# A change to a kernel

A Trainium2 kernel in Tile for eight cores. Each change is traced through the code before it is run; then its result is given, and at the end why.

## The reference

~~~python
import numpy as np
import jax
import jax.numpy as jnp
def _softmax(x, axis=-1):
    return jax.nn.softmax(x, axis=axis)
def _gelu(x):
    return jax.nn.gelu(x, approximate=True)
def _silu(x):
    return jax.nn.silu(x)
def _sigmoid(x):
    return jax.nn.sigmoid(x)
def _layernorm(x, axis=-1, eps=1e-05):
    m = jnp.mean(x, axis=axis, keepdims=True)
    v = jnp.var(x, axis=axis, keepdims=True)
    return (x - m) / jnp.sqrt(v + eps)
def _scatter_add(tgt, idx, src, axis=0):
    return tgt.at[idx].add(src)
def _segment_sum(src, seg, n):
    return jax.ops.segment_sum(src, seg, n)
kernel_name = 'mk_xattn_ffn_d1_seqx_r4_953d0d'
def setup_float32(seed: int=0):
    np.random.seed(seed)
    _w = jnp.asarray
    def _rec_inputs():
        import jax
        import jax.numpy as jnp
        _rk = jax.random.key(0)
        x = 7.22e-05 + 1 * jax.random.normal(jax.random.fold_in(_rk, 1), (16, 256, 256), jnp.float32)
        _lenS = 256 - jax.random.randint(jax.random.fold_in(_rk, 7), (16,), 0, max(1, 256 // 4) + 1, jnp.int32)
        _lenS2 = 256 - jax.random.randint(jax.random.fold_in(_rk, 8), (16,), 0, max(1, 256 // 4) + 1, jnp.int32)
        fside_BxSxS_0 = 4.13588e-05 + 0.999923 * jax.random.normal(jax.random.fold_in(_rk, 11), (16, 256, 256), jnp.float32)
        _ctx_1024P = jax.random.normal(jax.random.fold_in(_rk, 12), (16, 16, 256), jnp.float32)
        _ctx_1024c = jax.random.dirichlet(jax.random.fold_in(_rk, 512), 0.3 * jnp.ones((16,), jnp.float32), (16, 256))
        _ctx_1024t = jnp.einsum('bsk,bkd->bsd', _ctx_1024c, _ctx_1024P)
        _ctx_1024t = _ctx_1024t * jax.lax.rsqrt(jnp.mean(jnp.square(_ctx_1024t)) + 1e-12) * 0.953939
        ctx_1024 = -0.000761806 + 0.999296 * (_ctx_1024t + 0.3 * jax.random.normal(jax.random.fold_in(_rk, 612), (16, 256, 256), jnp.float32))
        return (x, fside_BxSxS_0, ctx_1024)
    x, fside_BxSxS_0, ctx_1024 = _rec_inputs()
    def _L0_xattn_setup():
        import jax, jax.numpy as jnp
        import numpy as np
        DIM = 256
        HEADS = 16
        HEAD_DIM = DIM // HEADS
        B, N1, N2, SLOTS = (8, 256, 256, 64)
        key = jax.random.key(0)
        ks = jax.random.split(key, 12)
        s = 1.0 / np.sqrt(DIM)
        return {'x1': jax.random.normal(ks[0], (B, N1, DIM), dtype=jnp.float32), 'x2': jax.random.normal(ks[1], (B, N2, DIM), dtype=jnp.float32), 'memory_k': jax.random.normal(ks[2], (B, SLOTS, DIM), dtype=jnp.float32), 'memory_v': jax.random.normal(ks[3], (B, SLOTS, DIM), dtype=jnp.float32), 'Wq': jax.random.normal(ks[4], (DIM, DIM), dtype=jnp.float32) * s, 'bq': jnp.zeros((DIM,), dtype=jnp.float32), 'Wk': jax.random.normal(ks[5], (DIM, DIM), dtype=jnp.float32) * s, 'bk': jnp.zeros((DIM,), dtype=jnp.float32), 'Wv': jax.random.normal(ks[6], (DIM, DIM), dtype=jnp.float32) * s, 'bv': jnp.zeros((DIM,), dtype=jnp.float32), 'Wp': jax.random.normal(ks[7], (DIM, DIM), dtype=jnp.float32) * s, 'bp': jnp.zeros((DIM,), dtype=jnp.float32)}
    _L0_xattn_all = _L0_xattn_setup()
    _L0_xattn_in = {k: v for k, v in _L0_xattn_all.items() if k in ('Wq', 'bq', 'Wk', 'bk', 'Wv', 'bv', 'Wp', 'bp')}
    del _L0_xattn_all
    def _L0_ffn_setup():
        import jax, jax.numpy as jnp
        import numpy as np
        B, S, H = (2, 256, 256)
        E, F = (8, 1024)
        GATE_TEMP = 0.1
        key = jax.random.key(0)
        ks = jax.random.split(key, 6)
        s_h = 1.0 / np.sqrt(H)
        s_f = 1.0 / np.sqrt(F)
        return {'hidden_states': jax.random.normal(ks[0], (B, S, H), dtype=jnp.float32), 'w_router': jax.random.normal(ks[1], (H, E), dtype=jnp.float32) * s_h, 'w_gating': jax.random.normal(ks[2], (H, E), dtype=jnp.float32) * s_h, 'w_gate': jax.random.normal(ks[3], (E, H, F), dtype=jnp.float32) * s_h, 'w_up': jax.random.normal(ks[4], (E, H, F), dtype=jnp.float32) * s_h, 'w_down': jax.random.normal(ks[5], (E, F, H), dtype=jnp.float32) * s_f}
    _L0_ffn_all = _L0_ffn_setup()
    _L0_ffn_in = {k: v for k, v in _L0_ffn_all.items() if k in ('w_router', 'w_gating', 'w_gate', 'w_up', 'w_down')}
    del _L0_ffn_all
    return {'x': x, 'fside_BxSxS_0': fside_BxSxS_0, 'ctx_1024': ctx_1024, 'L0_xattn_Wq': _L0_xattn_in['Wq'], 'L0_xattn_bq': _L0_xattn_in['bq'], 'L0_xattn_Wk': _L0_xattn_in['Wk'], 'L0_xattn_bk': _L0_xattn_in['bk'], 'L0_xattn_Wv': _L0_xattn_in['Wv'], 'L0_xattn_bv': _L0_xattn_in['bv'], 'L0_xattn_Wp': _L0_xattn_in['Wp'], 'L0_xattn_bp': _L0_xattn_in['bp'], 'L0_ffn_w_router': _L0_ffn_in['w_router'], 'L0_ffn_w_gating': _L0_ffn_in['w_gating'], 'L0_ffn_w_gate': _L0_ffn_in['w_gate'], 'L0_ffn_w_up': _L0_ffn_in['w_up'], 'L0_ffn_w_down': _L0_ffn_in['w_down']}
def reference_float32(x, fside_BxSxS_0, ctx_1024, L0_xattn_Wq, L0_xattn_bq, L0_xattn_Wk, L0_xattn_bk, L0_xattn_Wv, L0_xattn_bv, L0_xattn_Wp, L0_xattn_bp, L0_ffn_w_router, L0_ffn_w_gating, L0_ffn_w_gate, L0_ffn_w_up, L0_ffn_w_down):
    import jax
    import jax.numpy as jnp
    def _L0_xattn_ref(x1, x2, memory_k, memory_v, Wq, bq, Wk, bk, Wv, bv, Wp, bp):
        import jax, jax.numpy as jnp
        import numpy as np
        DIM = 256
        HEADS = 16
        HEAD_DIM = DIM // HEADS
        B, N1, N2, SLOTS = (8, 256, 256, 64)
        Bn, Nq, C = x1.shape
        H, D = (HEADS, HEAD_DIM)
        scale = D ** (-0.5)
        q = (x1 @ Wq + bq).reshape(Bn, Nq, H, D).transpose(0, 2, 1, 3)
        k = x2 @ Wk + bk
        v = x2 @ Wv + bv
        k = jnp.concatenate([k, memory_k], axis=1)
        v = jnp.concatenate([v, memory_v], axis=1)
        Nkv = k.shape[1]
        k = k.reshape(Bn, Nkv, H, D).transpose(0, 2, 1, 3)
        v = v.reshape(Bn, Nkv, H, D).transpose(0, 2, 1, 3)
        attn = jnp.einsum('bhqd,bhkd->bhqk', q, k) * scale
        attn = jax.nn.softmax(attn, axis=-1)
        out = jnp.einsum('bhqk,bhkd->bhqd', attn, v)
        out = out.transpose(0, 2, 1, 3).reshape(Bn, Nq, C)
        return out @ Wp + bp
    def _L0_ffn_ref(hidden_states, w_router, w_gating, w_gate, w_up, w_down):
        import jax, jax.numpy as jnp
        import numpy as np
        B, S, H = (2, 256, 256)
        E, F = (8, 1024)
        GATE_TEMP = 0.1
        x = hidden_states
        router_probs = jax.nn.softmax(jnp.einsum('bsh,he->bse', x, w_router), axis=-1)
        gate_weights = jax.nn.softmax(jnp.einsum('bsh,he->bse', x, w_gating) / GATE_TEMP, axis=-1)
        g = jnp.einsum('bsh,ehf->ebsf', x, w_gate)
        u = jnp.einsum('bsh,ehf->ebsf', x, w_up)
        h = jax.nn.silu(g) * u
        expert_out = jnp.einsum('ebsf,efh->ebsh', h, w_down)
        cw = router_probs * gate_weights
        cw = cw / (jnp.sum(cw, axis=-1, keepdims=True) + 1e-09)
        out = jnp.einsum('ebsh,bse->bsh', expert_out, cw)
        return out
    x = x + _L0_xattn_ref(_layernorm(x, axis=-1), fside_BxSxS_0, ctx_1024, ctx_1024, L0_xattn_Wq, L0_xattn_bq, L0_xattn_Wk, L0_xattn_bk, L0_xattn_Wv, L0_xattn_bv, L0_xattn_Wp, L0_xattn_bp)
    x = x + _L0_ffn_ref(_layernorm(x, axis=-1), L0_ffn_w_router, L0_ffn_w_gating, L0_ffn_w_gate, L0_ffn_w_up, L0_ffn_w_down)
    return x
_drawn_inputs = setup_float32
def setup_float32(seed=0):
    import zlib
    import numpy as np
    out = dict(_drawn_inputs(seed))
    spreads = {'L0_xattn_bq': (0.0, 0.271),
     'L0_xattn_bk': (0.0, 0.394),
     'L0_xattn_bv': (0.0, 0.1),
     'L0_xattn_bp': (0.0, 0.1)}
    factors = {}
    for name, (base, spread) in spreads.items():
        noise = np.random.default_rng([zlib.crc32(name.encode()), seed]).standard_normal(out[name].shape)
        drawn = base * np.exp(spread * noise) if base else spread * noise
        out[name] = jnp.asarray(drawn.astype(out[name].dtype))
    for name, factor in factors.items():
        out[name] = (out[name] * factor).astype(out[name].dtype)
    return out
def setup_inputs():
    return {k: jnp.asarray(v).astype(jnp.bfloat16) for k, v in setup_float32(0).items()}
def reference(**inputs):
    out = reference_float32(**{k: v.astype(jnp.float32) for k, v in inputs.items()})
    return jax.tree.map(lambda v: v.astype(jnp.bfloat16), out)
~~~

## The kernel

This version passes the check below.

~~~python
import ml_dtypes
import numpy as np
import concourse.bass as bass
from concourse import mybir
BF = mybir.dt.bfloat16
F32 = mybir.dt.float32
ACT = mybir.ActivationFunctionType
ALU = mybir.AluOpType
AX = mybir.AxisListType
ENG = mybir.EngineType
NB = 2
NE = 8
C = 256
FF = 1024
SUM_LO, SUM_HI = 1e-12, 1e12
def input_shard_spec():
    s = (("core_a", "core_b", "hbm"), None, None)
    return {"x": s, "fside_BxSxS_0": s, "ctx_1024": s}
def kernel(tc, ins, outs):
    nc = tc.nc
    x, fs, cx = ins["x"], ins["fside_BxSxS_0"], ins["ctx_1024"]
    out = outs[0]
    const_np = np.eye(128, dtype=np.float32)
    const_dr = nc.inline_tensor(const_np.astype(ml_dtypes.bfloat16), name="const_tab")
    with (
        tc.sbuf_pool(name="const", bufs=1) as cp,
        tc.sbuf_pool(name="wts", bufs=1) as wp,
        tc.sbuf_pool(name="acts", bufs=2) as ap,
        tc.sbuf_pool(name="pt", bufs=2) as ptp,
        tc.sbuf_pool(name="work", bufs=3) as kp,
        tc.sbuf_pool(name="hp", bufs=3) as hp,
        tc.psum_pool(name="ps_gu", bufs=3) as ps_gu,
        tc.psum_pool(name="ps_sc", bufs=4) as ps_sc,
        tc.psum_pool(name="ps_o", bufs=1) as ps_o,
        tc.manual_schedule(engines={ENG.PE, ENG.Activation, ENG.DVE, ENG.Pool}),
    ):
        def bank(shape, dt=F32):
            return ps_gu.tile(shape, dt, name="gu")
        def sbank(shape, dt=F32):
            return ps_sc.tile(shape, dt, name="sc")
        xin, fin, cin = [], [], []
        for b in range(NB):
            xin.append(ap.tile([128, 2, C], BF, name="xin"))
            fin.append(ap.tile([128, 2, C], BF, name="fin"))
            cin.append(ap.tile([128, 2, C], BF, name="cin"))
        const = cp.tile([128, 128], BF, name="const")
        ident = const[:]
        def ldx(eng, dst, src, b):
            eng.dma_start(out=dst[:], in_=src[b].rearrange("(p t) c -> p t c", t=2))
        wraw = {n: cp.tile([128, 2, C], BF, name="raw" + n) for n in ("Wk", "Wq", "Wv")}
        def ldw(eng, n):
            eng.dma_start(out=wraw[n][:], in_=ins["L0_xattn_" + n][:, :].rearrange("(p k) n -> p k n", k=2))
        brow = cp.tile([1, 2, C], BF, name="brow")
        bvB = cp.tile([128, C], BF, name="bvB")
        bpB = cp.tile([128, C], BF, name="bpB")
        wpp = cp.tile([128, 2, C], BF, name="wpp")
        wrt = cp.tile([128, 2, 16], BF, name="wrt")
        wg, wu, wd = [], [], []
        def lde(e):
            g = wp.tile([128, 2, FF], BF, name=f"wg{e}")
            u = wp.tile([128, 2, FF], BF, name=f"wu{e}")
            d = wp.tile([128, 8, C], BF, name=f"wd{e}")
            nc.sync.dma_start(out=g[:], in_=ins["L0_ffn_w_gate"][e].rearrange("(p k) f -> p k f", k=2))
            nc.sync.dma_start(out=u[:], in_=ins["L0_ffn_w_up"][e].rearrange("(p k) f -> p k f", k=2))
            nc.sync.dma_start(out=d[:], in_=ins["L0_ffn_w_down"][e].rearrange("(t p) n -> p t n", p=128))
            wg.append(g); wu.append(u); wd.append(d)
        def zero(eng, t):
            eng.memset(t.bitcast(F32), 0.0)
        one1 = cp.tile([1, 1], BF, name="one1")
        ones = cp.tile([128, 128], BF, name="ones")
        bpad = cp.tile([1, 2, 4, 4, 32], BF, name="bpad")
        mhalf = cp.tile([128, 2], F32, name="mhalf")
        bcol = cp.tile([128, 8], F32, name="bcol")
        wpad = {n: cp.tile([128, 2, 16, 32], BF, name="pad" + n) for n in ("Wk", "Wq")}
        VA = [ap.tile([128, 4, 16, 32], BF, name="va") for _ in range(NB)]
        rsum = cp.tile([128, 4, 4, 4], F32, name="rsum")
        xb = [cp.tile([128, 2, C], F32, name=f"xb{b}") for b in range(NB)]
        nc.gpsimd.dma_start(out=brow[:, 1, :], in_=ins["L0_xattn_bk"][:].unsqueeze(0))
        nc.gpsimd.dma_start(out=brow[:, 0, :], in_=ins["L0_xattn_bq"][:].unsqueeze(0))
        xv = x[0].rearrange("(p t) c -> p t c", t=2)
        nc.sync.dma_start(out=xin[0][:, 0, :], in_=xv[:, 0, :])
        ldx(nc.scalar, fin[0], fs, 0)
        nc.sync.dma_start(out=const[:], in_=const_dr[:, :])
        ldw(nc.scalar, "Wk")
        ldw(nc.sync, "Wq")
        nc.sync.dma_start(out=xin[0][:, 1, :], in_=xv[:, 1, :])
        ldx(nc.sync, cin[0], cx, 0)
        ldw(nc.sync, "Wv")
        nc.sync.dma_start(out=bvB[:], in_=ins["L0_xattn_bv"][:].unsqueeze(0).broadcast_to([128, C]))
        lde(0)
        ldx(nc.sync, xin[1], x, 1)
        ldx(nc.sync, fin[1], fs, 1)
        ldx(nc.sync, cin[1], cx, 1)
        nc.vector.memset(ones[:], 1.0)
        zero(nc.vector, bpad[:])
        nc.vector.memset(bpad[:, 1, :, :, 16:17], 1.0)
        nc.vector.memset(one1[:], 1.0)
        zero(nc.vector, wpad["Wk"][:])
        zero(nc.vector, wpad["Wq"][:])
        zero(nc.gpsimd, VA[0][:, 2:4])
        nc.gpsimd.memset(VA[0][:, 2:4, :, 16:17], 1.0)
        nc.gpsimd.memset(mhalf[:], -0.5)
        def pool_va():
            zero(nc.gpsimd, VA[0][:, 0:2])
            nc.gpsimd.memset(VA[0][:, 0:2, :, 16:17], 1.0)
        def pool_late():
            zero(nc.gpsimd, VA[1][:])
            nc.gpsimd.memset(VA[1][:, :, :, 16:17], 1.0)
            nc.sync.dma_start(out=wpp[:], in_=ins["L0_xattn_Wp"][:, :].rearrange("(i p) n -> p i n", i=2))
            nc.sync.dma_start(out=bpB[:], in_=ins["L0_xattn_bp"][:].unsqueeze(0).broadcast_to([128, C]))
            nc.sync.dma_start(out=wrt[:, :, 0:8], in_=ins["L0_ffn_w_router"][:, :].rearrange("(p k) n -> p k n", k=2))
            nc.sync.dma_start(out=wrt[:, :, 8:16], in_=ins["L0_ffn_w_gating"][:, :].rearrange("(p k) n -> p k n", k=2))
            for e in range(1, NE):
                lde(e)
        late = []
        def run_late():
            while late:
                late.pop(0)()
        def heads(ap2):
            return ap2.rearrange("p (h d) -> p h d", d=16)
        def pr(ap3):
            return ap3.rearrange("p j r -> p (j r)")
        def cp_eng(eng, o, i):
            if eng is nc.scalar:
                eng.copy(o, i)
            else:
                eng.tensor_copy(o, i)
        def bias_a():
            bps = ps_o.tile([128, 8], F32, name="po")
            for i in (1, 0):
                nc.vector.tensor_copy(bpad[:, i, :, :, 0:16], brow[:, i, :].rearrange("p (g j d) -> p g j d", g=4, j=4))
                for g in range(4):
                    nc.tensor.matmul(bps[:, i * 4 + g:i * 4 + g + 1], lhsT=pr(bpad[:, i, g, :, :]),
                                     rhs=one1[:], start=True, stop=True)
            return bps
        def bias_b(bps):
            nc.vector.tensor_copy(bcol[:], bps[:])
        def ln_ops(src, eng=nc.gpsimd):
            st = kp.tile([128, 6], F32, name="ln_st")
            mv = kp.tile([128, 2], F32, name="ln_mv")
            rs = kp.tile([128, 1], F32, name="ln_rs")
            return (mv, rs), [
                lambda: nc.vector.bn_stats(st[:], src()),
                lambda: nc.vector.bn_aggr(mv[:], st[:]),
                lambda: eng.tensor_scalar(rs[:], mv[:, 1:2], 1e-5, None, op0=ALU.add),
                lambda: nc.gpsimd.tensor_tensor(rs[:], rs[:], mhalf[:, 0:1], op=ALU.pow),
            ]
        def ln_a(src):
            st, ops = ln_ops(lambda: src, nc.vector)
            for fn in ops:
                fn()
            return st
        def ln_b(eng, dst, src, mv, rs):
            eng.tensor_scalar(dst, src, mv[:, 0:1], rs[:], op0=ALU.subtract, op1=ALU.mult)
        def tr_in(src, tp):
            for k in range(2):
                nc.tensor.transpose(tp[:, k, :], src.rearrange("p (c k) -> p k c", k=2)[:, k, :], ident)
        QT, KT = {}, {}
        class Prep:
            def __init__(self, b):
                self.b = b
                QT[b] = ap.tile([128, 4, 256], BF, name="qt")
                KT[b] = ap.tile([128, 4, 512], BF, name="kt")
                self.fT = ap.tile([128, 2, 256], BF, name="fT")
                self.x1 = ap.tile([128, 2, C], BF, name="x1")
                self.xT = ap.tile([128, 2, 256], BF, name="x1T")
                self.st = {}
                self.pm = bank
            def f_t(self, eng):
                tp = self.pm([128, 2, 2, 128], BF)
                for t in range(2):
                    tr_in(fin[self.b][:, t, :], tp[:, t])
                for k in range(2):
                    cp_eng(eng, self.fT[:, k, :].rearrange("p (t q) -> p t q", t=2), tp[:, :, k, :])
            def ln1(self, t):
                self.st[t] = ln_a(xin[self.b][:, t, :])
            def ln1_ops(self, t):
                self.st[t], ops = ln_ops(lambda: xin[self.b][:, t, :])
                return ops
            def ln2(self, t, eng):
                ln_b(eng, self.x1[:, t, :], xin[self.b][:, t, :], *self.st[t])
            def x_t(self, t, eng):
                tp = self.pm([128, 2, 128], BF)
                tr_in(self.x1[:, t, :], tp)
                cp_eng(eng, self.xT[:, :, t * 128:(t + 1) * 128], tp[:])
            def ctx_v(self, eng):
                for t in range(2):
                    cp_eng(eng, VA[self.b][:, 2 + t, :, 0:16], heads(cin[self.b][:, t, :]))
            def ctx_k(self, gp, n, eng):
                tp = self.pm([128, n, 2, 128], BF)
                for i in range(n):
                    for t in range(2):
                        nc.tensor.transpose(tp[:, i, t, :], pr(VA[self.b][:, 2 + t, 4 * (gp + i):4 * (gp + i) + 4, :]), ident)
                cp_eng(eng, KT[self.b][:, gp:gp + n, 256:512], tp[:].rearrange("p g t q -> p g (t q)"))
            def k(self, g, eng):
                p = self.pm([128, 256])
                for k in range(2):
                    nc.tensor.matmul(p[:], lhsT=pr(wpad["Wk"][:, k, 4 * g:4 * g + 4, :]), rhs=self.fT[:, k, :],
                                     start=(k == 0), stop=(k == 1))
                if eng is nc.scalar:
                    eng.activation(KT[self.b][:, g, 0:256], p[:], ACT.Identity, bias=bcol[:, 4 + g:5 + g])
                else:
                    eng.tensor_scalar(KT[self.b][:, g, 0:256], p[:], bcol[:, 4 + g:5 + g], None, op0=ALU.add)
            def q(self, t, g0, n):
                p = self.pm([128, n, 128])
                for i in range(n):
                    for k in range(2):
                        nc.tensor.matmul(p[:, i, :], lhsT=pr(wpad["Wq"][:, k, 4 * (g0 + i):4 * (g0 + i) + 4, :]),
                                         rhs=self.xT[:, k, t * 128:(t + 1) * 128], start=(k == 0), stop=(k == 1))
                nc.vector.tensor_tensor(QT[self.b][:, g0:g0 + n, t * 128:(t + 1) * 128], p[:],
                                        bcol[:, g0:g0 + n].unsqueeze(2).broadcast_to([128, n, 128]), op=ALU.add)
            def v(self, t):
                pv = self.pm([128, C])
                for k in range(2):
                    nc.tensor.matmul(pv[:], lhsT=self.fT[:, k, t * 128:(t + 1) * 128], rhs=wraw["Wv"][:, k, :],
                                     start=(k == 0), stop=(k == 1))
                nc.vector.tensor_tensor(VA[self.b][:, t, :, 0:16], heads(pv[:]), heads(bvB[:]), op=ALU.add)
        class Unit:
            def __init__(self, b, t):
                self.b, self.t, self.u = b, t, 2 * b + t
                self.ts = slice(t * 128, (t + 1) * 128)
                self.pt, self.s = {}, {}
                self.on = None
                self.pm = sbank
            def scores(self, g, js=(0, 1, 2, 3)):
                qt, kt = QT[self.b], KT[self.b]
                if g not in self.pt:
                    self.pt[g] = ptp.tile([128, 4, 4, 128], BF, name="pt")
                for j in js:
                    self.s[j] = sbank([128, 512])
                for kk in range(4):
                    for j in js:
                        r = slice(32 * j, 32 * j + 32)
                        nc.tensor.matmul(self.s[j][:, kk * 128:(kk + 1) * 128], lhsT=kt[r, g, kk * 128:(kk + 1) * 128],
                                         rhs=qt[r, g, self.ts], start=True, stop=True)
            def exp(self, g, j):
                nc.scalar.activation(self.pt[g][:, j, :, :].rearrange("p k q -> p (k q)"), self.s[j][:], ACT.Exp, scale=0.25)
            def maxsub(self, g):
                qt, kt = QT[self.b], KT[self.b]
                mx = kp.tile([128, 4, 32], BF, name="rc")
                nc.vector.memset(mx[:], 0.0)
                for j in range(4):
                    r = slice(32 * j, 32 * j + 32)
                    s = sbank([128, 512])
                    nc.tensor.matmul(s[:], lhsT=qt[r, g, self.ts], rhs=kt[r, g, :], start=True, stop=True)
                    nc.vector.tensor_reduce(mx[:, j, 16:17], s[:], axis=AX.X, op=ALU.max, negate=True)
                mt = self.pm([128, 128])
                nc.tensor.matmul(mt[:], lhsT=pr(mx[:]), rhs=ident, start=True, stop=True)
                nc.vector.tensor_tensor(qt[:, g, self.ts], qt[:, g, self.ts], mt[:], op=ALU.add)
            def pv(self, g):
                po = self.pm([128, 4, 32])
                for j in range(4):
                    for kk in range(4):
                        nc.tensor.matmul(po[:, j, 0:17], lhsT=self.pt[g][:, j, kk, :],
                                         rhs=VA[self.b][:, kk, 4 * g + j, 0:17], start=(kk == 0), stop=(kk == 3))
                def fin():
                    if self.on is None:
                        self.on = ap.tile([128, 16, 16], BF, name="on")
                        self.onT = ap.tile([128, 2, 128], BF, name="onT")
                    rc = rsum[:, self.u, g, :]
                    nc.vector.reciprocal(rc, po[:, :, 16])
                    nc.vector.tensor_tensor(self.on[:, 4 * g:4 * g + 4, :], po[:, :, 0:16],
                                            rc.unsqueeze(2).broadcast_to([128, 4, 16]), op=ALU.mult)
                late.append(fin)
            def tr(self, i):
                tp = self.pm([128, 128], BF)
                nc.tensor.transpose(tp[:], self.on[:, 8 * i:8 * i + 8, :].rearrange("p h d -> p (h d)"), ident)
                late.append(lambda: nc.vector.tensor_copy(self.onT[:, i, :], tp[:]))
            def oproj(self, ks=(0, 1)):
                if ks[0] == 0:
                    self.pp = self.pm([128, C])
                pp = self.pp
                for k in ks:
                    nc.tensor.matmul(pp[:], lhsT=self.onT[:, k, :], rhs=wpp[:, k, :], start=(k == 0), stop=(k == 1))
                if ks[-1] != 1:
                    return
                def fin():
                    self.xr = hp.tile([128, C], F32, name="xr")
                    nc.vector.tensor_tensor(self.xr[:], pp[:], xb[self.b][:, self.t, :], op=ALU.add)
                late.append(fin)
            def ln2_ops(self, eng=nc.gpsimd):
                self.st, ops = ln_ops(lambda: self.xr[:], eng)
                return ops
            def ln2(self):
                self.x2 = kp.tile([128, C], BF, name="x2")
                ln_b(nc.vector, self.x2[:], self.xr[:], *self.st)
            def x2t(self):
                tp = self.pm([128, 2, 128], BF)
                tr_in(self.x2[:], tp)
                def fin():
                    self.xnT = hp.tile([128, 2, 128], BF, name="xnT")
                    nc.vector.tensor_copy(self.xnT[:], tp[:])
                late.append(fin)
            def router1(self):
                lg = self.pm([128, 16])
                for k in range(2):
                    nc.tensor.matmul(lg[:], lhsT=self.xnT[:, k, :], rhs=wrt[:, k, :], start=(k == 0), stop=(k == 1))
                def fin():
                    self.l4 = kp.tile([128, 2, 8], F32, name="l4")
                    self.m4 = kp.tile([128, 2], F32, name="m4")
                    self.lgv = lg[:].rearrange("p (r e) -> p r e", r=2)
                    nc.vector.tensor_reduce(self.m4[:], self.lgv, axis=AX.X, op=ALU.max)
                late.append(fin)
            def router_sub(self):
                nc.vector.tensor_tensor(self.l4[:], self.lgv, self.m4[:].unsqueeze(2).broadcast_to([128, 2, 8]), op=ALU.subtract)
            def router_exp(self):
                nc.scalar.activation(self.l4[:, 0, :], self.l4[:, 0, :], ACT.Exp)
                nc.scalar.activation(self.l4[:, 1, :], self.l4[:, 1, :], ACT.Exp, scale=10.0)
            def router2(self, half):
                self.cw = hp.tile([128, 8], F32, name="cw")
                l4, cw = self.l4, self.cw
                s4 = kp.tile([128, 2], F32, name="s4")
                s2 = kp.tile([128, 1], F32, name="s2")
                v = nc.vector
                return [
                    lambda: v.tensor_reduce(s4[:], l4[:], axis=AX.X, op=ALU.add),
                    lambda: v.reciprocal(s4[:], s4[:]),
                    lambda: v.tensor_tensor(l4[:], l4[:], s4[:].unsqueeze(2).broadcast_to([128, 2, 8]), op=ALU.mult),
                    lambda: v.tensor_tensor(cw[:], l4[:, 0, :], l4[:, 1, :], op=ALU.mult),
                    lambda: v.tensor_reduce(s2[:], cw[:], axis=AX.X, op=ALU.add),
                    lambda: v.tensor_scalar(s2[:], s2[:], 1e-9, None, op0=ALU.add),
                    lambda: v.reciprocal(s2[:], s2[:]),
                    lambda: v.tensor_scalar(cw[:], cw[:], s2[:], 0.5 if half else 1.0, op0=ALU.mult, op1=ALU.mult),
                ]
            def router2_all(self, half):
                for fn in self.router2(half):
                    fn()
        def gu(un, e, f):
            if f == 0:
                un.h = getattr(un, "h", {})
                un.h[e] = hp.tile([128, 8, 128], BF, name="h")
            pg = bank([128, 2, 256])
            for i, w in enumerate((wg[e], wu[e])):
                for ff in range(2):
                    for k in range(2):
                        nc.tensor.matmul(pg[:, i, ff * 128:(ff + 1) * 128],
                                         lhsT=w[:, k, (f + ff) * 128:(f + ff + 1) * 128], rhs=un.xnT[:, k, :],
                                         start=(k == 0), stop=(k == 1))
            return pg
        def act(un, e, f, pg, mode):
            hv = un.h[e][:, f:f + 2, :].rearrange("p f q -> p (f q)")
            if mode == "S":
                sg = kp.tile([128, 256], BF, name="sg")
                nc.scalar.activation(sg[:], pg[:, 0, :], ACT.Silu)
                nc.vector.tensor_tensor(hv, sg[:], pg[:, 1, :], op=ALU.mult)
                return
            th = kp.tile([128, 256], F32, name="th")
            tg = kp.tile([128, 256], BF, name="tg")
            nc.scalar.activation(th[:], pg[:, 0, :], ACT.Tanh, scale=0.5)
            if mode == "P":
                us = kp.tile([128, 256], BF, name="us")
                nc.scalar.copy(us[:], pg[:, 1, :])
            nc.vector.scalar_tensor_tensor(tg[:], in0=th[:], scalar=1.0, in1=pg[:, 0, :], op0=ALU.add, op1=ALU.mult)
            if mode == "P":
                nc.gpsimd.tensor_tensor(hv, tg[:], us[:], op=ALU.mult)
            else:
                nc.vector.tensor_tensor(hv, tg[:], pg[:, 1, :], op=ALU.mult)
        def down(un, e, f):
            if f == 0:
                un.po = sbank([128, C]) if un is u3 and e == NE - 1 else ps_o.tile([128, C], F32, name="po")
            for i in (f, f + 1):
                nc.tensor.matmul(un.po[:], lhsT=un.h[e][:, i, :], rhs=wd[e][:, i, :], start=(i == 0), stop=(i == 7))
            if f == 6:
                po = un.po
                def fin():
                    if e == NE - 1:
                        un.fo = hp.tile([128, C], BF, name="fo")
                    dst = un.fo[:] if e == NE - 1 else un.xr[:]
                    nc.vector.scalar_tensor_tensor(dst, in0=po[:], scalar=un.cw[:, e:e + 1], in1=un.xr[:],
                                                   op0=ALU.mult, op1=ALU.add)
                    if e == NE - 1:
                        un.send()
                late.append(fin)
        class Send:
            def __init__(self, src, shape, name):
                self.every = ap.tile([128, 8] + shape, BF, name=name)
                self.cm = tc.collective(replica_groups=[list(range(8))], shared_outs=[self.every[:]], sems=1)
                self.cc = self.cm.__enter__()
                self.cc.remote_dma_broadcast_einops(self.every[:], src[:], remote_sem=self.cc.sems[0], repeat="R p f -> S p R f")
            def recv(self):
                self.cc.wait_inc(self.cc.sems[0], 16, acquire=[self.every[:]])
                self.cm.__exit__(None, None, None)
                return self.every
        ov = out[:, :, :].rearrange("(r b) (p t) c -> b t p r c", b=2, t=2)
        def store(un):
            every = un.snd.recv()
            nc.sync.dma_start(out=ov[un.b, un.t], in_=every[:])
        def check_a():
            ok = kp.tile([128, 64], F32, name="okt")
            okb = kp.tile([128, 4], BF, name="okb")
            okr = kp.tile([128, 1], F32, name="okr")
            sv = rsum[:].rearrange("p u g j -> p (u g j)")
            v = nc.vector
            return okb, [
                lambda: v.tensor_scalar(ok[:], sv, SUM_LO, None, op0=ALU.is_ge),
                lambda: v.scalar_tensor_tensor(ok[:], in0=sv, scalar=SUM_HI, in1=ok[:], op0=ALU.is_le, op1=ALU.mult),
                lambda: v.tensor_reduce(okr[:], ok[:], axis=AX.X, op=ALU.min),
                lambda: v.tensor_copy(okb[:], okr[:].broadcast_to([128, 4])),
            ]
        def check_b(okb):
            cnt = sbank([128, 4])
            nc.tensor.matmul(cnt[:], lhsT=ones[:], rhs=okb[:], start=True, stop=True)
            return cnt
        def check_c(cnt):
            bad = kp.tile([128, 4], BF, name="badt")
            nc.vector.tensor_scalar(bad[:], cnt[:], 127.5, None, op0=ALU.is_lt)
            return Send(bad, [4], "okev")
        def check_d(snd):
            every = snd.recv()
            okr = kp.tile([1, 1], F32, name="okr1")
            flag = cp.tile([1, 1], mybir.dt.int32, name="flag")
            nc.vector.tensor_reduce(okr[:], every[0:1, :, 0], axis=AX.X, op=ALU.max)
            late.append(lambda: nc.vector.tensor_copy(flag[:], okr[:]))
            return flag
        p0, p1 = Prep(0), Prep(1)
        u0, u1, u2, u3 = units = [Unit(0, 0), Unit(0, 1), Unit(1, 0), Unit(1, 1)]
        u0.pm = u1.pm = bank
        def pad_w(n, eng):
            for k in range(2):
                eng.tensor_copy(wpad[n][:, k, :, 0:16], heads(wraw[n][:, k, :]))
        def warm(n, pool=None):
            wt = (pool or bank)([128, 128])
            for _ in range(n):
                nc.tensor.matmul(wt[:], lhsT=ones[:], rhs=ones[:], start=True, stop=True)
        def sc(un, g, i):
            un.scores(g, (2 * i, 2 * i + 1))
            un.exp(g, 2 * i)
            un.exp(g, 2 * i + 1)
        def xbias(b):
            for t in range(2):
                nc.gpsimd.tensor_tensor(xb[b][:, t, :], xin[b][:, t, :], bpB[:], op=ALU.add)
        warm(25, sbank)
        p0.ln1(0)
        p0.f_t(nc.scalar)
        bps = bias_a()
        warm(4, sbank)
        p0.ln2(0, nc.vector)
        pad_w("Wk", nc.vector)
        pad_w("Wq", nc.gpsimd)
        p0.ctx_v(nc.vector)
        bias_b(bps)
        p0.x_t(0, nc.vector)
        p0.k(0, nc.scalar)
        p0.ctx_k(0, 1, nc.scalar)
        p0.q(0, 0, 2)
        p0.ln1(1)
        pool_va()
        pool_late()
        sc(u0, 0, 0)
        sc(u0, 0, 1)
        p0.ctx_k(1, 1, nc.vector)
        p0.k(1, nc.vector)
        p0.ln2(1, nc.vector)
        p0.v(0)
        sc(u0, 1, 0)
        p0.v(1)
        p0.q(0, 2, 2)
        sc(u0, 1, 1)
        p0.k(2, nc.vector)
        p0.ctx_k(2, 2, nc.vector)
        u0.pv(0); run_late()
        sc(u0, 2, 0)
        p0.k(3, nc.vector)
        sc(u0, 2, 1)
        u0.pv(1); run_late()
        xbias(0)
        p1.ctx_v(nc.gpsimd)
        xbias(1)
        p0.x_t(1, nc.vector)
        sc(u0, 3, 0)
        p1.f_t(nc.vector)
        u0.tr(0); run_late()
        p0.q(1, 0, 2)
        sc(u0, 3, 1)
        u0.pv(2); run_late()
        p1.k(0, nc.vector)
        ln10, ln11 = p1.ln1_ops(0), p1.ln1_ops(1)
        ln10[0]()
        warm(4)
        u0.pv(3); run_late()
        ln11[0]()
        sc(u1, 0, 0)
        sc(u1, 0, 1)
        u0.oproj((0,))
        u0.tr(1); run_late()
        for fn in ln10[1:] + ln11[1:]:
            fn()
        warm(4)
        u0.oproj((1,)); run_late()
        for fn in u0.ln2_ops(nc.vector):
            fn()
        sc(u1, 1, 0)
        warm(6)
        u1.pv(0); run_late()
        sc(u1, 1, 1)
        u0.ln2()
        p0.q(1, 2, 2)
        warm(3)
        u0.x2t(); run_late()
        p1.ln2(0, nc.vector)
        p1.ln2(1, nc.vector)
        p1.v(0)
        slots, early = {}, {}
        def at(i, fn):
            slots.setdefault(i, []).append(fn)
        def group_slots(un, g, i):
            at(i, lambda: un.scores(g))
            for j in range(4):
                at(i + 1 + j, lambda j=j: un.exp(g, j))
            at(i + 5, lambda: un.pv(g))
            if g % 2:
                early.setdefault(i + 7, []).append(lambda: un.tr(g // 2))
                at(i + 7, run_late)
        def post_slots(un, i, half):
            ops, r2 = [], {}
            def el(j, fn):
                early.setdefault(j, []).append(fn)
            at(i, un.oproj)
            at(i + 1, lambda: ops.extend(un.ln2_ops()))
            at(i + 1, lambda: ops[0]())
            at(i + 1, lambda: late.append(ops[1]))
            at(i + 2, lambda: ops[2]())
            at(i + 2, lambda: ops[3]())
            at(i + 3, un.ln2)
            el(i + 6, un.x2t)
            at(i + 6, run_late)
            el(i + 8, un.router1)
            at(i + 8, run_late)
            at(i + 8, lambda: late.append(un.router_sub))
            at(i + 9, un.router_exp)
            at(i + 10, lambda: r2.update(ops=un.router2(half)))
            for k in range(8):
                at(i + 10 + k // 2, lambda k=k: (late.append if k % 2 else (lambda f: f()))(r2["ops"][k]))
        u0.pm = u1.pm = p1.pm = sbank
        at(0, lambda: u0.router1())
        at(1, lambda: u0.router_sub())
        at(2, lambda: u0.router_exp())
        at(2, lambda: u1.pv(1))
        r20 = {}
        at(3, lambda: r20.update(ops=u0.router2(True)))
        for k in range(8):
            at(3 + k // 2, lambda k=k: (late.append if k % 2 and k < 7 else (lambda f: f()))(r20["ops"][k]))
        at(3, lambda: u1.tr(0))
        for i, fn in ((11, lambda: p1.ctx_k(0, 2, nc.scalar)),
                      (12, lambda: p1.x_t(0, nc.scalar)), (16, lambda: p1.q(0, 0, 4)),
                      (18, lambda: p1.v(1)), (20, lambda: p1.k(1, nc.vector)), (26, lambda: p1.k(2, nc.vector)), (19, lambda: p1.x_t(1, nc.scalar)),
                      (27, lambda: p1.ctx_k(2, 2, nc.vector)), (34, lambda: p1.k(3, nc.vector)), (36, lambda: p1.q(1, 0, 4))):
            at(i, fn)
        group_slots(u1, 2, 5)
        group_slots(u1, 3, 13)
        post_slots(u1, 21, True)
        for g in range(4):
            group_slots(u2, g, 22 + 8 * g)
        post_slots(u2, 54, True)
        for g in range(4):
            group_slots(u3, g, 56 + 8 * g)
        post_slots(u3, 88, False)
        chk = {}
        at(100, lambda: chk.update(zip(("ok", "ops"), check_a())))
        for k in range(4):
            at(100 + k, lambda k=k: chk["ops"][k]())
        at(110, lambda: chk.update(cnt=check_b(chk["ok"])))
        at(110, lambda: late.append(lambda: chk.update(snd=check_c(chk["cnt"]))))
        at(119, lambda: chk.update(flag=check_d(chk["snd"])))
        at(123, lambda: chk.update(bad=nc.values_load(chk["flag"][:], min_val=0, max_val=1)))
        for c in range(3):
            def send(c=c):
                units[c].snd = Send(units[c].fo, [C], "every")
            units[c].send = send
            if c < 2:
                at(32 * (c + 1) + 16, lambda c=c: store(units[c]))
        at(96 + 13, lambda: store(u2))
        def send3():
            u3.snd = Send(u3.fo, [C], "every")
            store(u3)
        u3.send = send3
        NS = 32 * 4
        PD = (3, 5)
        pgs = {}
        def where(i):
            c, s = divmod(i, 32)
            return units[c], s // 4, 2 * (s % 4)
        def apass(i):
            mode = "S" if i >= 96 else ("P" if i % 8 not in PD else "D")
            act(*where(i), pgs.pop(i), mode)
        def downs(i):
            if i >= 4 and i % 4 != 3:
                down(*where(i - 4))
                if i % 4 == 2:
                    down(*where(i - 3))
        for i in range(NS):
            pgs[i] = gu(*where(i))
            if i == NS - 1:
                downs(i - 1)
            run_late()
            if i > 0:
                apass(i - 1)
            for fn in early.get(i, ()):
                fn()
            if i < NS - 2:
                downs(i)
            for fn in slots.get(i, ()):
                fn()
        for i in range(NS - 4, NS - 1):
            down(*where(i))
        apass(NS - 1)
        run_late()
        down(*where(NS - 1))
        run_late()
        with tc.If(chk["bad"] > 0):
            for bt in ((0, 0), (0, 1), (1, 0), (1, 1)):
                un = Unit(*bt)
                for g in range(4):
                    un.maxsub(g)
                    un.scores(g)
                    for j in range(4):
                        un.exp(g, j)
                    un.pv(g); run_late()
                un.tr(0); un.tr(1); run_late()
                un.oproj(); run_late()
                for fn in un.ln2_ops():
                    fn()
                un.ln2()
                un.x2t(); run_late()
                un.router1(); run_late()
                un.router_sub()
                un.router_exp()
                un.router2_all(True)
                def send(un=un):
                    un.snd = Send(un.fo, [C], "every")
                    store(un)
                un.send = send
                for e in range(NE):
                    for f in range(0, 8, 2):
                        act(un, e, f, gu(un, e, f), "D")
                    for f in range(0, 8, 2):
                        down(un, e, f)
                    run_late()
~~~

## The check

Each version is built for the chip and then run in the instruction-level simulator with its race detector on. The run must end, and the outputs must be finite and agree with the reference within bounds. A version can fail by a data race, a semaphore race, a deadlock, NaN or inf, wrong values, a read of memory that it has not written, or a refusal by the build. The simulator fills memory that was never written with NaN and refuses most reads of bytes that still belong to an earlier tile. Tile gives a tile its slot at its first write; tiles of one tag take their slots in the order in which the code first writes them, while other ready work may be reordered; a deadlock over slots is found when the kernel is built. The race detector takes semaphore waits and drains, with what follows from them, as order. Queue order serves between TensorE's matmuls and transposes, except in the row-tile case below; on another engine it does not order a compute instruction's write after an earlier compute instruction's read, whatever the distance. It also counts as data races, when nothing orders them, two engines on one PSUM bank and 32-partition quadrant, reads included; two matmuls from different row tiles of one tiling mode into one bank and quadrant; and two Pool instructions in which different Q7 cores both read or both write the same 16 partitions, the cores being counted from each operand's start partition. A wait on an engine's compute instruction covers its earlier compute instructions. Most reads of SBUF or PSUM bytes last written under another tensor's name are refused, padding included.

## Change 1, to the kernel above

~~~diff
--- before.py
+++ after.py
@@ -312,7 +312,7 @@
                 s4 = kp.tile([128, 2], F32, name="s4")
                 s2 = kp.tile([128, 1], F32, name="s2")
                 v = nc.vector
-                return [
+                ops = [
                     lambda: v.tensor_reduce(s4[:], l4[:], axis=AX.X, op=ALU.add),
                     lambda: v.reciprocal(s4[:], s4[:]),
                     lambda: v.tensor_tensor(l4[:], l4[:], s4[:].unsqueeze(2).broadcast_to([128, 2, 8]), op=ALU.mult),
@@ -322,6 +322,9 @@
                     lambda: v.reciprocal(s2[:], s2[:]),
                     lambda: v.tensor_scalar(cw[:], cw[:], s2[:], 0.5 if half else 1.0, op0=ALU.mult, op1=ALU.mult),
                 ]
+                if not half:
+                    ops.append(lambda: v.tensor_scalar(cw[:, 0:1], cw[:, 0:1], 0.5, None, op0=ALU.mult))
+                return ops
             def router2_all(self, half):
                 for fn in self.router2(half):
                     fn()
@@ -509,8 +512,7 @@
                 at(i + 1 + j, lambda j=j: un.exp(g, j))
             at(i + 5, lambda: un.pv(g))
             if g % 2:
-                early.setdefault(i + 7, []).append(lambda: un.tr(g // 2))
-                at(i + 7, run_late)
+                at(i + 6, lambda: un.tr(g // 2))
         def post_slots(un, i, half):
             ops, r2 = [], {}
             def el(j, fn):
@@ -521,7 +523,7 @@
             at(i + 1, lambda: late.append(ops[1]))
             at(i + 2, lambda: ops[2]())
             at(i + 2, lambda: ops[3]())
-            at(i + 3, un.ln2)
+            at(i + 4, un.ln2)
             el(i + 6, un.x2t)
             at(i + 6, run_late)
             el(i + 8, un.router1)
@@ -529,7 +531,7 @@
             at(i + 8, lambda: late.append(un.router_sub))
             at(i + 9, un.router_exp)
             at(i + 10, lambda: r2.update(ops=un.router2(half)))
-            for k in range(8):
+            for k in range(8 if half else 9):
                 at(i + 10 + k // 2, lambda k=k: (late.append if k % 2 else (lambda f: f()))(r2["ops"][k]))
         u0.pm = u1.pm = p1.pm = sbank
         at(0, lambda: u0.router1())
@@ -546,15 +548,15 @@
                       (18, lambda: p1.v(1)), (20, lambda: p1.k(1, nc.vector)), (26, lambda: p1.k(2, nc.vector)), (19, lambda: p1.x_t(1, nc.scalar)),
                       (27, lambda: p1.ctx_k(2, 2, nc.vector)), (34, lambda: p1.k(3, nc.vector)), (36, lambda: p1.q(1, 0, 4))):
             at(i, fn)
-        group_slots(u1, 2, 5)
-        group_slots(u1, 3, 13)
+        group_slots(u1, 2, 6)
+        group_slots(u1, 3, 14)
         post_slots(u1, 21, True)
         for g in range(4):
             group_slots(u2, g, 22 + 8 * g)
-        post_slots(u2, 54, True)
+        post_slots(u2, 53, True)
         for g in range(4):
-            group_slots(u3, g, 56 + 8 * g)
-        post_slots(u3, 88, False)
+            group_slots(u3, g, 54 + 8 * g)
+        post_slots(u3, 85, False)
         chk = {}
         at(100, lambda: chk.update(zip(("ok", "ops"), check_a())))
         for k in range(4):
@@ -581,7 +583,7 @@
             c, s = divmod(i, 32)
             return units[c], s // 4, 2 * (s % 4)
         def apass(i):
-            mode = "S" if i >= 96 else ("P" if i % 8 not in PD else "D")
+            mode = "S" if i >= 100 else ("P" if i % 8 not in PD else "D")
             act(*where(i), pgs.pop(i), mode)
         def downs(i):
             if i >= 4 and i % 4 != 3:
~~~

### Trace

1. The diff, hunk by hunk.
   - `router2`: returns `ops`, with a ninth op when `half` is false. It touches `cw[:, 0:1]` (tag `cw`, F32 in SBUF).
   - `group_slots`: `un.tr(g // 2)` moves from `early` at i+7 to the slots of i+6, and the `run_late` at i+7 goes. It touches one `sc` bank, `on` and `onT`.
   - `post_slots`: `un.ln2` moves from i+3 to i+4, and the router loop covers 9 ops when `half` is false.
   - Schedule: u1 groups 2 and 3 start at 6 and 14 (were 5 and 13), `post_slots(u2)` at 53 (54), the u3 groups at 54+8g (56+8g), and `post_slots(u3)` at 85 (88).
   - `apass`: mode "S" now starts at 100 instead of 96.

2. Order inside an iteration: `gu`, `run_late()`, `apass(i - 1)`, `early`, `downs`, `slots`. An entry put in `late` from a slot of iteration n is therefore emitted near the start of n+1, unless an explicit `run_late` comes first.

3. Does the ninth op match the arithmetic? Modes "P" and "D" form `(th + 1) * g * u` with `th = tanh(g/2)`, which is 2·silu(g)·u. Mode "S" forms silu(g)·u.
   - Iterations 96 to 99 are `where` = (u3, e=0, f=0,2,4,6). By `i % 8` = 0,1,2,3 they become P,P,P,D, so all of expert 0 is doubled.
   - u3 is the only unit with `half` false, and its op halves exactly column 0 of `cw`. Experts 1 to 7 stay "S" with factor 1. The factors agree.
   - The fallback uses `router2_all(True)` with mode "D" throughout: eight ops, each weight halved. It is untouched.

4. When is the ninth op emitted relative to the eighth and to the consumer? For u3, i = 85, so `r2` is filled at 95.
   - k=0,1 fall at 95, k=6,7 at 98 and k=8 at 99. Odd k goes to `late`, so k=7 is emitted in the `run_late` of 99. k=8 is even and runs at once in the slots of 99, after k=7.
   - The first reader of `un.cw[:, 0:1]` is the `fin` of `down(u3, 0, 6)`. `downs(102)` issues that, and its `fin` is emitted at 103, after k=8.
   - The op is a VectorE `tensor_scalar` on F32 in SBUF with an immediate, in place. It follows another VectorE write of the same tile. The Trainium skill's VectorE page warns that a read after a write on that engine is not safe by queue order alone; here the tile accesses are tracked and the wait is generated from them.

5. Does the moved `tr` read `on` before it is written? u1 group 3 starts at 14: `pv(3)` in the slots of 19, `fin` in `run_late` of 20, `tr(1)` in the slots of 20. The `onT` copy is emitted in `run_late` of 21, and `oproj` reads it in the slots of 21.
   - u2: group 1 at 30 gives pv 35, fin 36, tr 36, copy 37. Group 3 at 46 gives pv 51, fin 52, tr 52, copy 53, `oproj` 53.
   - u3: group 1 at 62 gives pv 67, fin 68, tr 68. Group 3 at 78 gives pv 83, fin 84, tr 84, copy 85, `oproj` 85.
   - u1's own `tr(0)` stays at 3, behind the `fin` of `pv(1)` from 2. `g` is a parameter of `group_slots`, so the lambda binds the proper group. Every read has its writer ahead of it.

6. Can `sc` (4 slots) deadlock? `scores` needs all four, so a live tile whose last reader is emitted later could block it. Each point, by emission order:
   - 6: `tr(0)` from 3 was copied at 4; none live. Exps at 7 to 10.
   - 11: `ctx_k` copies at once, then `pv(2)` is held until 12. At 12 `x_t(0)` copies at once.
   - 14: none live; exps at 15 to 18.
   - 16: the list runs `p1.q` first, before exp j=1. Three score tiles are live after the exp of 15, leaving exactly one free slot, and `q` finishes with its own VectorE read. Tight, but it fits.
   - 18: `v(1)` precedes exp j=3, with one score tile live. 19: `x_t(1)` and `pv(3)`. 20: `k(1)` and `tr(1)`.
   - 21: `pp`, read by the `xr` add at 22, before the u2 `scores` in the slots of 22.
   - 27: `x2t`, `ctx_k` and `pv` fit. 30: `lg` is last read by `router_sub` in `run_late` of 30, before `scores`.
   - 36: `q(1)` at once, and `tr(0)` copied at 37, before `scores` at 38.

7. Same question for the shifted end of u2. `pp` is written at 53 and read in `run_late` of 54; u3's first `scores` is in the slots of 54, after it. At 59 early `x2t` is copied by the slot's `run_late`, then `pv`. At 61 `lg` is written; `router_sub` comes in `run_late` of 62, before the `scores` of 62. At 68 `tr(0)` is copied at 69, before 70. After 78 no loop `scores` follows; `x2t` at 91 and `lg` at 93 stand alone. No cycle found.

8. Removed `run_late` at i+7: does anything rely on it? The `onT` copy was its purpose, and that now runs in the ordinary `run_late` of i+7, before the slots. Other `late` entries keep their order in the list and run an iteration later at most.

9. LayerNorm with `ln2` at i+4: u1 has `xr` at 22, `bn_stats` 22, `bn_aggr` 23, add and pow 23, `ln2` 25, `x2t` 27. For u3: 86, 86, 87, 87, 89, 91. `xnT` is first read by `router1` at 29, 61 and 93, then by `gu` from 32, 64 and 96, and is emitted at 27, 59 and 91. `cw` for u2 ends at 67 and is first used at 71.

10. Do earlier starts press other tags? `xr` has 3 slots; u3 writes it at 86 while u0's last use was 35. `on` has 2; u3 first writes at 60, and u1's last read is `tr` at 20. `pt` has 2; u3's exp at 55 needs u2 group 2's `pv`, issued at 43. u3 `scores` at 54 read `QT[1]` for t=1, filled by `p1.q(1, 0, 4)` at 36, and `KT[1]`, complete at 34.

11. "P" at 96 to 98 adds `us`, `tg` and a Pool multiply on SBUF only: `us` is copied from PSUM by ScalarE, so Pool never touches PSUM. Operands start at partition 0, so the Q7 split is aligned. `h` is read by `down` from 100 on.

12. The check path reads `rsum` at 100; its last write is now the `fin` at 84. Sends and stores keep their iterations, and semaphores are unchanged.

13. Forecast: no fault was met. The riskiest new access is the tight slot for `p1.q` at 16, closed by the exp j=0 emitted at 15; next is the in-place `cw[:, 0:1]`, closed by k=8 at 99 against the read at 103. A pass is expected.

Verdict before the run: it passes the check (chance of passing: 91 in 100).

### Result

The version passed the check.

## Why change 1 passed

A near version gave wrong values:

~~~text
AssertionError: relative error 6.807926e-02 > 2e-2
assert 0.06807925866519639 < 0.02
~~~

From that version to this one:

~~~diff
--- before.py
+++ after.py
@@ -313,5 +313,5 @@
                 s2 = kp.tile([128, 1], F32, name="s2")
                 v = nc.vector
-                return [
+                ops = [
                     lambda: v.tensor_reduce(s4[:], l4[:], axis=AX.X, op=ALU.add),
                     lambda: v.reciprocal(s4[:], s4[:]),
@@ -323,4 +323,7 @@
                     lambda: v.tensor_scalar(cw[:], cw[:], s2[:], 0.5 if half else 1.0, op0=ALU.mult, op1=ALU.mult),
                 ]
+                if not half:
+                    ops.append(lambda: v.tensor_scalar(cw[:, 0:1], cw[:, 0:1], 0.5, None, op0=ALU.mult))
+                return ops
             def router2_all(self, half):
                 for fn in self.router2(half):
@@ -510,6 +513,5 @@
             at(i + 5, lambda: un.pv(g))
             if g % 2:
-                early.setdefault(i + 7, []).append(lambda: un.tr(g // 2))
-                at(i + 7, run_late)
+                at(i + 6, lambda: un.tr(g // 2))
         def post_slots(un, i, half):
             ops, r2 = [], {}
@@ -522,5 +524,5 @@
             at(i + 2, lambda: ops[2]())
             at(i + 2, lambda: ops[3]())
-            at(i + 3, un.ln2)
+            at(i + 4, un.ln2)
             el(i + 6, un.x2t)
             at(i + 6, run_late)
@@ -530,5 +532,5 @@
             at(i + 9, un.router_exp)
             at(i + 10, lambda: r2.update(ops=un.router2(half)))
-            for k in range(8):
+            for k in range(8 if half else 9):
                 at(i + 10 + k // 2, lambda k=k: (late.append if k % 2 else (lambda f: f()))(r2["ops"][k]))
         u0.pm = u1.pm = p1.pm = sbank
@@ -547,13 +549,13 @@
                       (27, lambda: p1.ctx_k(2, 2, nc.vector)), (34, lambda: p1.k(3, nc.vector)), (36, lambda: p1.q(1, 0, 4))):
             at(i, fn)
-        group_slots(u1, 2, 5)
-        group_slots(u1, 3, 13)
+        group_slots(u1, 2, 6)
+        group_slots(u1, 3, 14)
         post_slots(u1, 21, True)
         for g in range(4):
             group_slots(u2, g, 22 + 8 * g)
-        post_slots(u2, 54, True)
+        post_slots(u2, 53, True)
         for g in range(4):
-            group_slots(u3, g, 56 + 8 * g)
-        post_slots(u3, 88, False)
+            group_slots(u3, g, 54 + 8 * g)
+        post_slots(u3, 85, False)
         chk = {}
         at(100, lambda: chk.update(zip(("ok", "ops"), check_a())))
~~~

The place most likely to break is the scale of u3's expert 0. `mode = "S" if i >= 100 else (...)` sends iterations 96 to 99 (u3, e=0, f=0, 2, 4, 6) through the tanh form, as P, P, P, D. That form stores (1 + tanh(g/2))·g·u, which is twice silu(g)·u. u3's router is built with `post_slots(u3, 85, False)`, so its weights carry the factor 1.0, right for the "S" experts 1 to 7 only.

`ops.append(lambda: v.tensor_scalar(cw[:, 0:1], cw[:, 0:1], 0.5, None, op0=ALU.mult))` halves just that column, and `range(8 if half else 9)` emits it, in the slots of 99. The reader, the `fin` of `down(u3, 0, 6)`, comes at 103.

The near version's diff does not touch `apass`, so it too had the bound 100, but it lacked the ninth op. Expert 0 of u3 entered the sum doubled. That is finite and unflagged, which fits `relative error 6.807926e-02 > 2e-2`. The other lines that differ only move instructions, and their old forms stand in the passing kernel above, from which the near version differs only in that bound; a run with the halving alone added is not shown. The deciding rule, that the weight's factor must match the activation's, comes from the code.

The trace in hindsight. The forecast was right. Step 3 decided it: expert 0 is doubled by modes P, P, P, D, and only `cw[:, 0:1]` is halved; step 4's order (k=7 in the `run_late` of 99, k=8 in its slots, read at 103) recounts correctly. The slot counts of steps 6 and 7 hold, including `p1.q` at 16 with three score tiles live. The result settles the doubts over `sc` slots at build time and over the in-place `cw` write in the simulator; it shows nothing about a chip run.

To carry over. When a change moves the boundary between an activation form that yields twice the value and one that yields it exactly, recount which experts of which unit fall on each side and check that each combine-weight column has the matching factor before its first read.
